# A change to a kernel

A Trainium2 kernel in raw Bass. Each change is traced through the code before it is run; then its result is given, and at the end why.

## The inputs

From the reference program:

~~~python
kernel_name = 'mk_conv_preact_d1_conv_nchw128_r4_7ad01b'
~~~

The reference program's inputs, by name, type and shape:

~~~text
x: float32 [32, 32, 110, 110]
L0_conv_conv_w: float32 [1, 32, 7, 7]
L0_conv_conv_b: float32 [1]
L0_conv_bn_g: float32 [1]
L0_conv_bn_b: float32 [1]
L0_conv_bn_m: float32 [1]
L0_conv_bn_v: float32 [1]
L0_conv_w_qkv: float32 [96, 32]
L0_conv_b_qkv: float32 [96]
L0_conv_w_o: float32 [32, 32]
L0_conv_b_o: float32 [32]
L0_conv_ln1_g: float32 [32]
L0_conv_ln1_b: float32 [32]
L0_conv_w1: float32 [64, 32]
L0_conv_b1: float32 [64]
L0_conv_w2: float32 [32, 64]
L0_conv_b2: float32 [32]
L0_conv_ln2_g: float32 [32]
L0_conv_ln2_b: float32 [32]
~~~

## The kernel

This version passes the check below. Parts that the changes do not touch are left out, as marked.

~~~python
import concourse.bass as bass
from concourse import mybir
from contextlib import ExitStack
def preact_conv_token_attention(
    nc, x, conv_w, conv_b, bn_g, bn_b, bn_m, bn_v, w_qkvT, b_qkv, w_oT, b_o, ln1_g, ln1_b,
    w1T, b1, w2T, b2, ln2_g, ln2_b, pos, const, out,
):
    f32, bf16, fp16, u32 = mybir.dt.float32, mybir.dt.bfloat16, mybir.dt.float16, mybir.dt.uint32
    ALU, ACT, AX = mybir.AluOpType, mybir.ActivationFunctionType, mybir.AxisListType.X
    B, C, H, _ = x.shape
    HW = H * H
    NB = 128 // C
    G = B // NB
    NH, HD = 8, C // 8
    K, HALF = 192, 96
# ... lines 16 to 22 stand in the diff
    TOPK_STEPS = 25
    table = [nc.dram_tensor(f"table{n}", [HW * NB, C], f32).ap() for n in range(TABLES)]
    table_jt = [t.rearrange("(j i b) c -> j i (b c)", j=H, b=NB) for t in table]
    conv_rows = nc.dram_tensor("conv_rows", [NB * KS, 7, 16, H], f32).ap()
    imp_flat = [nc.dram_tensor(f"imp_flat{n}", [NB * HW, 1], f32).ap() for n in range(2)]
    parts_dram = nc.dram_tensor("parts_dram", [G, 3, NB, H, H], bf16).ap()
    ctx = ExitStack()
    with ctx:
        def sb(name, shape, dt=f32):
            return ctx.enter_context(nc.sbuf_tensor(name, shape, dt))
        def pb(name, shape, dt=f32):
            return ctx.enter_context(nc.psum_tensor(name, shape, dt))
        counted = {}
        def raised(name, per=1, step=1):
            s = ctx.enter_context(nc.semaphore(name))
            counted[s.name] = per, step
            return s
        def upto(s, g, k=None):
            per, step = counted[s.name]
            return step * (per * g + (per if k is None else k + 1))
        NCONST = const.shape[1]
        cst = sb("cst", [128, NCONST])
        at = [0]
# ... lines 46 to 55 left out
        slot_col = take(HALF, 2)
# ... lines 57 to 84 left out
        mom = sb("mom", [128, G, 6])
# ... lines 86 to 108 left out
        jcol = yy[0:HALF].rearrange("p b j -> p (b j)").bitcast(bf16).rearrange("p (k j) -> p k j", j=H)
        col = sb("col", [HALF, 8])
# ... lines 111 to 138 left out
        sc = pb("sc", [128, 2, 512])
        pp = pb("pp", [128, 512])
        ms = pb("ms", [128, 512])
# ... lines 142 to 145 left out
        x_in = [[raised(f"x_in{p}_{c}", 1, 16) for c in range(XC)] for p in range(2)]
        xt_tr = raised("xt_tr", U)
        xt_cp = raised("xt_cp", U)
        tab_w = [raised(f"tab_w{i}", U // 2, 16) for i in range(2)]
        var_ok = raised("var_ok")
        rstd_ok = raised("rstd_ok")
        xn_ok = raised("xn_ok", XC)
        conv_ok = raised("conv_ok", 7)
# ... lines 154 to 201 left out
        t1_cp = raised("t1_cp")
        h_ok = raised("h_ok")
        h_cp = raised("h_cp")
        ff_ok = raised("ff_ok")
        v2_ok = raised("v2_ok")
        r2_ok = raised("r2_ok")
        t2_ok = raised("t2_ok")
        scat = raised("scat", 1, 8 * 16)
        rt_in = [raised(f"rt_in{i}", U // 4, 16) for i in range(4)]
        ib_in = [raised(f"ib_in{i}", U // 4, 16) for i in range(4)]
        rt_tr = raised("rt_tr", U)
        ib_ok = raised("ib_ok", U)
        wgt_ok = raised("wgt_ok", U)
        res_ok = raised("res_ok", U)
        fin_ok = raised("fin_ok", U)
# ... lines 217 to 229 stand in the diff
        loads = [0]
        @block.sync
        def _(sp):
            def load(dst, src):
# ... lines 234 to 241 stand in the diff
            load(cst[:], const)
            for c in range(XC):
                load_x(0, c)
            for b in range(NB):
                load(w_small[C * b:C * b + C], conv_w)
            sp.wait_ge(dve_set, upto(dve_set, 0, 0))
            for b in range(NB):
                q = slice(C * b, C * b + C)
                for n, w in enumerate((wq, wk, wv)):
                    load(w[q, q], w_qkvT[:, n * C:(n + 1) * C])
                load(wo[q, q], w_oT)
                load(w1[q, b // 2, 64 * (b % 2):64 * (b % 2) + 64], w1T)
                for n in range(2):
                    load(qk_bias[q, n:n + 1], b_qkv[n * C:(n + 1) * C].rearrange("(c o) -> c o", o=1))
            for b in range(2):
# ... lines 257 to 262 left out
            for c in range(XC):
                load_x(1, c)
            def table_out(g, u):
                if u == 0 and g >= TABLES:
                    for i in range(4):
                        sp.wait_ge(rt_in[i], upto(rt_in[i], g - TABLES))
                sp.wait_ge(xt_cp, upto(xt_cp, g, u))
                sp.dma_start(table_jt[g % TABLES][:, 4 * u:4 * u + ROWS[u], :], xt[:, u % 2, 0:ROWS[u], :]).then_inc(tab_w[u % 2], 16)
            def back_in(g, u):
                if u == 0:
                    sp.wait_ge(scat, upto(scat, g))
                    sp.wait_ge(parts_w, upto(parts_w, g))
                if u >= 4:
                    sp.wait_ge(rt_tr, upto(rt_tr, g, u - 4))
                    sp.wait_ge(ib_ok, upto(ib_ok, g, u - 4))
                elif g >= 1:
                    sp.wait_ge(rt_tr, upto(rt_tr, g - 1, U - 4 + u))
                    sp.wait_ge(ib_ok, upto(ib_ok, g - 1, U - 4 + u))
                nr = ROWS[u]
                sp.dma_start(rt[:, u % 4, 0:nr, :], table_jt[g % TABLES][:, 4 * u:4 * u + nr, :]).then_inc(rt_in[u % 4], 16)
                sp.dma_start(imp_b[:, u % 4, 0:nr * H],
                             parts_dram[g, :, :, 4 * u:4 * u + nr, :].rearrange("q b i j -> (q b) (i j)")
                             ).then_inc(ib_in[u % 4], 16)
            def out_store(g, u):
                sp.wait_ge(fin_ok, upto(fin_ok, g, u))
                og = out.rearrange("(g b) c h w -> g (b c) h w", b=NB)[g]
                nr = ROWS[u]
                sp.dma_start(og[:, 4 * u:4 * u + nr, :].rearrange("p i j -> p (i j)"),
                             res[:, u % 2, 0:nr * H]).then_inc(out_w[u % 2], 16)
            def round_out(g, t):
                sp.wait_ge(cv_cp, upto(cv_cp, g, t))
                if t == 0 and g:
                    sp.wait_ge(y7_in, upto(y7_in, g - 1))
                for q in range(4):
                    sp.dma_start(conv_rows[:, t, 4 * q:4 * q + 4, :].rearrange("p r j -> p (r j)"),
                                 cvr[32 * q:32 * q + NB * KS, t % 2, :]).then_inc(cv_w[t % 2], 16)
            def taps_in(g):
                for i in range(2):
                    sp.wait_ge(cv_w[i], upto(cv_w[i], g))
                if g:
                    sp.wait_ge(y_ok, upto(y_ok, g - 1))
                rows = conv_rows.rearrange("(b k) t r j -> k (t r) b j", k=KS)
                for ki in range(KS):
                    o = DIL * (ki - 3)
                    i0, i1 = max(0, -o), min(H, H - o)
                    sp.dma_start(y7[i0:i1, :, ki, :], rows[ki, i0 + o:i1 + o, :, :]).then_inc(y7_in, 16)
            def imp_out(g):
                sp.wait_ge(imp_ok, upto(imp_ok, g))
                if g >= 2:
                    sp.wait_ge(tok_in, upto(tok_in, g - 2))
                    sp.wait_ge(imp_in, upto(imp_in, g - 2))
                sp.dma_start(imp_flat[g % 2].rearrange("(b i j) o -> i b (j o)", b=NB, i=H), ge[:]).then_inc(imp_w, 16)
            def flat_load(g):
                sp.wait_ge(imp_w, upto(imp_w, g))
                if g:
                    sp.wait_ge(cnt_ok, upto(cnt_ok, g - 1))
                sp.dma_start(flat[:], imp_flat[g % 2].rearrange("(p f) o -> p (f o)", f=FL)).then_inc(flat_in, 16)
            def imp_load(g):
                if g:
                    sp.wait_ge(im_ok, upto(im_ok, g - 1))
                sp.dma_start(imp[:], imp_flat[g % 2].rearrange("(b i j) o -> i b (j o)", b=NB, i=H)).then_inc(imp_in, 16)
            def parts_out(g):
                sp.wait_ge(part_ok, upto(part_ok, g))
# ... lines 326 to 336 stand in the diff
                for g, n in at(s, BACK - 2):
                    for u in range(4):
# ... lines 339 to 346 stand in the diff
                    taps_in(g)
                for g, n in at(s, IMP_OUT):
                    imp_out(g)
                for g, n in at(s, FLAT):
                    flat_load(g)
                for g, n in at(s, IMP_IN):
                    imp_load(g)
                for g, n in at(s, PARTS_OUT):
                    parts_out(g)
            for i in range(2):
                sp.wait_ge(out_w[i], upto(out_w[i], G - 1))
        NL = loads[0]
        @block.tensor
        def _(pe):
            mm = nc.tensor.matmul
            def unit_in(g, u):
                for c in range(XC):
                    if 4 * (u - 1) + 3 < c * XROWS <= 4 * u + ROWS[u] - 1:
                        pe.wait_ge(x_in[g % 2][c], upto(x_in[g % 2][c], g // 2))
                if u:
                    pe.wait_ge(xt_cp, upto(xt_cp, g, u - 1))
                elif g:
                    pe.wait_ge(xt_cp, upto(xt_cp, g - 1))
# ... lines 370 to 387 stand in the diff
                    j0, j1 = max(0, -shift), min(H, H - shift)
# ... lines 389 to 395 stand in the diff
                for value in backed[-1:]:
                    pe.wait_ge(res_ok, value)
                pe.wait_ge(cnt_ok, upto(cnt_ok, g, k))
                mm(tr[0:100, COUNT + k:COUNT + k + 1], blk[:], cnt[:], start=True, stop=True).then_inc(cnt_sum, 1)
                searched.append(upto(small_rd, g, k))
            def unit_back(g, u):
                nr = ROWS[u]
                for value in backed[-1:]:
                    pe.wait_ge(res_ok, value)
                for value in searched[-1:]:
                    pe.wait_ge(small_rd, value)
                backed.append(upto(res_ok, g, u))
                pe.wait_ge(rt_in[u % 4], upto(rt_in[u % 4], g, u // 4))
                for r in range(nr):
                    last = nc.tensor.transpose(tr[:, H * r:H * r + H], rt[:, u % 4, r, :], ident[0:H, 0:H])
# ... lines 411 to 432 left out
            def pick(g):
                pe.wait_ge(hot_ok, upto(hot_ok, g))
                if g >= 1:
                    pe.wait_ge(e_ok, upto(e_ok, g - 1))
                for half in range(2):
                    for b in range(NB):
                        last = mm(sc[0:HALF, half, 112 * b:112 * b + 111], hot[:, b, HALF * half:HALF * half + HALF],
                                  cs[:, b, 0:111], start=True, stop=True)
                last.then_inc(pick_ok, 1)
            def moments_spread(g):
                pe.wait_ge(diag_ok, upto(diag_ok, g))
                mm(pp[0:HALF, 0:256], ones[:, 0:HALF], diag[:], start=True, stop=True).then_inc(rep_ok, 1)
            def tokens_turn(g):
                pe.wait_ge(tok_ok, upto(tok_ok, g))
                for half in range(2):
                    last = nc.tensor.transpose(pp[:, HALF * half:HALF * half + HALF],
                                               tok[:, NB * half:NB * half + NB, :].rearrange("p b c -> p (b c)"), ident[0:HALF, 0:HALF])
                last.then_inc(tokt_ok, 1)
            def project(g):
                pe.wait_ge(tokt_cp, upto(tokt_cp, g))
                mm(sc[:, 0, 0:K], wq[:], tok_t[:], start=True, stop=True)
                mm(sc[:, 1, 0:K], wk[:], tok_t[:], start=True, stop=True)
                for half in range(2):
                    last = mm(ms[0:HALF, 128 * half:128 * half + 128], tok_t[:, HALF * half:HALF * half + HALF], wv[:],
                              start=True, stop=True)
                last.then_inc(qkv_ok, 1)
            def scores(g, k):
                b, half, pair = k // 8, (k // 4) % 2, k % 4
                if k == 0:
                    pe.wait_ge(qk_cp, upto(qk_cp, g))
                if half == 0:
                    pe.wait_ge(qm_ok, upto(qm_ok, g, 4 * b + pair))
                if k >= 2:
                    pe.wait_ge(e_ok, upto(e_ok, g, k - 2))
                for h in range(2):
                    last = mm(sc[0:HALF, k % 2, K * h:K * h + K], qm[:, 2 * pair + h, HALF * half:HALF * half + HALF],
                              k_t[:], start=True, stop=True)
# ... lines 470 to 514 left out
                    last = nc.tensor.transpose(pp[:, HALF * half:HALF * half + HALF],
                                               ra[:, NB * half:NB * half + NB, :].rearrange("p b c -> p (b c)"), ident[0:HALF, 0:HALF])
                last.then_inc(t1_tr, 1)
            def feed_in(g):
                pe.wait_ge(t1_cp, upto(t1_cp, g))
                for pair in range(2):
                    last = mm(sc[:, 0, K * pair:K * pair + K], w1[:, pair, :], act_t[:], start=True, stop=True)
                last.then_inc(h_ok, 1)
            def feed_last(g):
                pe.wait_ge(h_cp, upto(h_cp, g))
                for half in range(2):
                    for pair in range(2):
                        last = mm(ms[0:HALF, 128 * half + 64 * pair:128 * half + 64 * pair + 64],
                                  hid[:, pair, HALF * half:HALF * half + HALF], w2[:], start=True, stop=True)
                last.then_inc(ff_ok, 1)
# ... lines 530 to 543 stand in the diff
                    spread(g, n)
                for g, n in at(s, SEARCH, TOPK_STEPS):
                    count(g, n)
                for g, n in at(s, MASKS):
# ... lines 548 to 559 stand in the diff
                    feed(g)
                for g, n in at(s, MIX + 4):
# ... lines 562 to 576 stand in the diff
        @block.scalar
        def _(act):
            mine = [0]
            A = nc.scalar.activation
            def link(ins):
                mine[0] += 1
                ins.then_inc(own["act"], 1)
                act.wait_ge(own["act"], mine[0])
            def unit_in(g, u):
                act.wait_ge(xt_tr, upto(xt_tr, g, u))
                if u >= 2:
                    act.wait_ge(tab_w[u % 2], upto(tab_w[u % 2], g, u // 2 - 1))
                elif g:
                    act.wait_ge(tab_w[u % 2], upto(tab_w[u % 2], g - 1))
                nr = ROWS[u]
                nc.scalar.copy(xt[:, u % 2, 0:nr, :].rearrange("p r c -> p (r c)"), xb[0:H, 0:128 * nr]).then_inc(xt_cp, 1)
            def round_copy(g, t):
                act.wait_ge(conv_ok, upto(conv_ok, g, t))
                if t >= 2:
                    act.wait_ge(cv_w[t % 2], upto(cv_w[t % 2], g, t // 2 - 1))
                elif g:
                    act.wait_ge(cv_w[t % 2], upto(cv_w[t % 2], g - 1))
                if t < 6:
                    nc.scalar.copy(cvr[:, t % 2, :], cv[:, 0:4 * H]).then_inc(cv_cp, 1)
                else:
                    link(nc.scalar.copy(cvr[96:128, 0, 0:2 * H], cv[96:128, 0:2 * H]))
                    nc.scalar.copy(cvr[0:96, 0, :], cv[0:96, 0:4 * H]).then_inc(cv_cp, 1)
# ... lines 604 to 619 left out
            def project(g):
                act.wait_ge(qkv_ok, upto(qkv_ok, g))
                if g:
                    act.wait_ge(qm_ok, upto(qm_ok, g - 1))
                    act.wait_ge(s_ok, upto(s_ok, g - 1))
                A(q_t[:], sc[:, 0, 0:K], ACT.Identity, scale=-HD ** -0.5, bias=qk_bias[:, 0:1]).then_inc(qk_cp, 1)
                A(k_t[:], sc[:, 1, 0:K], ACT.Identity, bias=qk_bias[:, 1:2]).then_inc(qk_cp, 1)
            def exps(g, k):
# ... lines 628 to 633 left out
                for h in range(2):
                    last = A(pr[:, unit % 2, 2 * pair + h, :], sc[0:HALF, k % 2, K * h:K * h + K], ACT.Exp,
# ... lines 636 to 648 left out
                if unit:
                    act.wait_ge(ot_tr, upto(ot_tr, g, unit - 1))
                elif g:
                    act.wait_ge(ot_tr, upto(ot_tr, g - 1))
                nc.scalar.copy(o_t[:], ms[:, 0:2 * HALF].rearrange("p (a q) -> p a q", a=2)).then_inc(ot_cp, 1)
            def mix(g):
                act.wait_ge(oa_tr, upto(oa_tr, g))
                nc.scalar.copy(act_t[:], pp[:, 0:K]).then_inc(oa_cp, 1)
            def feed(g):
                act.wait_ge(t1_tr, upto(t1_tr, g))
                nc.scalar.copy(act_t[:], pp[:, 0:K]).then_inc(t1_cp, 1)
            def feed_in(g):
                act.wait_ge(h_ok, upto(h_ok, g))
                A(hid.rearrange("p a q -> p (a q)"), sc[:, 0, 0:2 * K], ACT.Relu, bias=b1_col[:]).then_inc(h_cp, 1)
            act.wait_ge(ready, 16 * NL)
# ... lines 664 to 682 stand in the diff
                    turn(g, 2 * n + 1)
# ... lines 684 to 689 stand in the diff
                    feed(g)
                for g, n in at(s, MIX + 4):
                    feed_in(g)
                for g, n in at(s, EMBED + 2):
                    embed(g)
                for g, n in at(s, EMBED + 3):
                    project(g)
                for g, n in at(s, GELU):
                    importance(g)
        @block.gpsimd
        def _(pool):
            gp = nc.gpsimd
            mine = [0]
            def link(ins):
                mine[0] += 1
                ins.then_inc(own["pool"], 1)
                pool.wait_ge(own["pool"], mine[0])
            def normalise(g, c):
# ... lines 708 to 712 left out
                v = X[g % 2][:, c * XROWS:(c + 1) * XROWS, :].rearrange("p r j -> p (r j)")
                gp.tensor_scalar(v, v, mom[:, g, 3:4], mom[:, g, 2:3], ALU.add, ALU.mult).then_inc(xn_ok, 1)
# ... lines 715 to 724 left out
            def gather(g, k):
                if k == 0:
                    pool.wait_ge(idx_ok, upto(idx_ok, g))
                    for i in range(2):
                        pool.wait_ge(tab_w[i], upto(tab_w[i], g))
                    pool.wait_ge(imp_w, upto(imp_w, g))
                    if g:
                        pool.wait_ge(tok_ok, upto(tok_ok, g - 1))
                    if g >= 2:
                        pool.wait_ge(t2_ok, upto(t2_ok, g - 2))
                for dst, src, n in ((tok_x[:, g % 2, k, :], table[g % TABLES], 0), (tok_imp[:, k:k + 1], imp_flat[g % 2], 1),
                                    (tok_pos[:, k, :], pos, 2)):
                    gp.indirect_dma_start(dst, None, src, bass.IndirectOffsetOnAxis(ap=idx[:, g % 2, n, k:k + 1], axis=0)
                                          ).then_inc(tok_in, 16)
# ... lines 739 to 747 left out
            def finish(g, u):
                pool.wait_ge(res_ok, upto(res_ok, g, u))
                v = res[:, u % 2, 0:ROWS[u] * H]
                gp.tensor_scalar(v, v, 1.0, mom[:, g, 0:1], ALU.mult, ALU.add).then_inc(fin_ok, 1)
            def scatter(g, part):
                pool.wait_ge(t2_ok, upto(t2_ok, g))
                for k in range(4 * part, 4 * part + 4):
                    gp.indirect_dma_start(table[g % TABLES], bass.IndirectOffsetOnAxis(ap=idx[:, g % 2, 0, k:k + 1], axis=0),
# ... lines 756 to 758 left out
            gp.tensor_tensor(bn[:, 7:8], bn[:, 7:8], eps_col[0:H, 0:1], ALU.pow).then_inc(bn_rstd, 1)
            power_in = eps_col[0:HALF, 0:1].broadcast_to([HALF, 8])
            for s in SLOTS:
                for g, n in at(s, SCORES, 16):
                    if n % 4 >= 2 and n < 14:
                        for pair in (2 * (n % 2), 2 * (n % 2) + 1):
                            masked(g, n // 4 * 4 + 4 + pair)
                for g, n in at(s, BACK, U):
                    finish(g, n)
                for g, n in at(s, MIX + 2):
                    pool.wait_ge(v1_ok, upto(v1_ok, g))
                    gp.tensor_tensor(rs[:, 2, :], rs[:, 1, :], power_in, ALU.pow).then_inc(r1_ok, 1)
                for g, n in at(s, MIX + 6):
                    pool.wait_ge(v2_ok, upto(v2_ok, g))
                    gp.tensor_tensor(rs[:, 2, :], rs[:, 1, :], power_in, ALU.pow).then_inc(r2_ok, 1)
# ... lines 774 to 781 stand in the diff
                    for g, n in at(s, SPLIT[k]):
                        split(g, k)
                for c in range(XC):
                    for g, n in at(s, NORMAL[c]):
                        normalise(g, c)
        @block.vector
        def _(dve):
            v = nc.vector
            mine = [0]
            def post(ins):
                mine[0] += 1
                ins.then_inc(own["dve"], 1)
            def sync():
                dve.wait_ge(own["dve"], mine[0])
            def link(ins):
                post(ins)
                sync()
            def piece(g, n):
                if n >= 25:
                    return
                if n % 5 == 0:
                    dve.wait_ge(x_in[g % 2][n // 5], upto(x_in[g % 2][n // 5], g // 2))
                post(v.bn_stats(stats[:, n, :], X[g % 2][:].rearrange("p i j -> p (i j)")[:, n * FL:(n + 1) * FL]))
            def moments(g):
# ... lines 806 to 808 left out
                v.tensor_scalar(mom[:, g, 4:5], mom[:, g, 1:2], EPS, None, ALU.add).then_inc(var_ok, 1)
            def count(g, k):
# ... lines 811 to 813 left out
                v.tensor_scalar(junk[:], flat[:], th[:, 0:1], None, ALU.is_ge, ALU.add, accum_out=cnt[:]).then_inc(cnt_ok, 1)
            def refine(g, k):
# ... lines 816 to 819 left out
                if k < TOPK_STEPS - 2:
                    link(v.scalar_tensor_tensor(th[:, 0:1], th[:, 1:2], -step / 2, th[:, 0:1], op0=ALU.add, op1=ALU.add))
                elif k == TOPK_STEPS - 2:
                    link(v.scalar_tensor_tensor(th[:, 2:3], th[:, 1:2], -step, th[:, 0:1], op0=ALU.add, op1=ALU.add))
                    link(v.tensor_scalar(th[:, 0:1], th[:, 2:3], step / 2, None, ALU.add))
                else:
                    link(v.tensor_tensor(th[:, 3:4], th[:, 1:2], th[:, 2:3], ALU.add))
            def find_first(g):
                v.tensor_scalar(tsel[:], first_chunk, th[:, 3:4], None, ALU.mult).then_inc(tsel_ok, 1)
            def find_masks(g):
# ... lines 830 to 835 left out
                for b in range(NB):
                    post(v.tensor_scalar(gt[:, b], imp[:, b], tb[:, b:b + 1], None, ALU.is_gt))
                    post(v.tensor_scalar(eq[:, b], imp[:, b], tb[:, b:b + 1], None, ALU.is_equal))
                sync()
                for b in range(NB):
                    post(v.tensor_tensor_scan(cg[:, b], gt[:, b], zrow[:], 0.0, ALU.add, ALU.add))
                    post(v.tensor_tensor_scan(ce[:, b], eq[:, b], zrow[:], 0.0, ALU.add, ALU.add))
                sync()
                link(v.tensor_copy(tot[:, 0:NB], cg[:, :, H - 1]))
                v.tensor_copy(tot[:, NB:2 * NB], ce[:, :, H - 1]).then_inc(tot_ok, 1)
            def find_ranks(g):
                dve.wait_ge(off_ok, upto(off_ok, g))
                post(v.tensor_copy(off[:, 0:8], tr[0:H, OFFS:OFFS + 8]))
                v.tensor_scalar(off[:, 8:12], tr[0:H, TOTS:TOTS + 4], -1.0, float(K), ALU.mult, ALU.add).then_inc(small_rd, 1)
                dve.wait_ge(small_rd, upto(small_rd, g))
                for b in range(NB):
                    post(v.tensor_scalar(ce[:, b], ce[:, b], off[:, 4 + b:5 + b], off[:, 8 + b:9 + b], ALU.add, ALU.min))
                post(v.tensor_tensor(off[:, 12:16], off[:, 4:8], off[:, 8:12], ALU.min))
                sync()
                for b in range(NB):
                    post(v.scalar_tensor_tensor(cs[:, b, 0:H], cg[:, b], off[:, b:b + 1], ce[:, b], op0=ALU.add, op1=ALU.add))
# ... lines 857 to 862 stand in the diff
                for b in range(NB - 1):
                    post(v.scalar_tensor_tensor(hot[:, b], iota_k, startend[:, NB + b:NB + b + 1], hot_a[:, b],
                                                op0=ALU.is_lt, op1=ALU.mult))
                v.scalar_tensor_tensor(hot[:, NB - 1], iota_k, startend[:, 2 * NB - 1:2 * NB], hot_a[:, NB - 1],
                                       op0=ALU.is_lt, op1=ALU.mult).then_inc(hot_ok, 1)
            def find_rest(g):
                post(v.tensor_tensor(gt[:, :, 1:H], cs[:, :, 1:H], cs[:, :, 0:H - 1], ALU.subtract))
                post(v.tensor_tensor(gt[:, :, 0], cs[:, :, 0], startend[:, 0:NB], ALU.subtract))
# ... lines 871 to 883 stand in the diff
                    rows = sc[0:HALF, half, 0:448].rearrange("p (b j) -> p b j", j=112)[:, :, 110]
                    post(v.scalar_tensor_tensor(pixf[:, 2, ks], rows, float(H), col[:, ks], op0=ALU.mult, op1=ALU.add))
                    post(v.scalar_tensor_tensor(pixf[:, 0, ks], col[:, ks], float(H), rows, op0=ALU.mult, op1=ALU.add))
                sync()
                post(v.scalar_tensor_tensor(pixf[:, 0], pixf[:, 0], float(NB), tab_base, op0=ALU.mult, op1=ALU.add))
                post(v.tensor_tensor(pixf[:, 1], pixf[:, 2], imp_base, ALU.add))
                sync()
                if g >= 2:
                    dve.wait_ge(scat, upto(scat, g - 2))
                v.tensor_copy(idx[:, g % 2], pixf[:]).then_inc(idx_ok, 1)
            def importance_sum(g, n):
                if n == 0:
                    dve.wait_ge(y7_in, upto(y7_in, g))
                b = slice(2 * n, 2 * n + 2)
                v.reduce_sum(yy[:, b], y7[:, b].rearrange("p b k j -> p b j k"), AX).then_inc(y_ok, 1)
            def importance(g, n):
# ... lines 900 to 902 left out
                link(v.tensor_scalar(yy[:, b], ge[:, b], 1.0, None, ALU.add))
                v.reciprocal(ge[:, b], yy[:, b]).then_inc(imp_ok, 1)
            def diagonals(g):
                post(v.tensor_scalar(diag[:, 0:128], ident, mom[:, g, 0:1], None, ALU.mult))
                v.tensor_scalar(diag[:, 128:256], ident, mom[:, g, 2:3], None, ALU.mult).then_inc(diag_ok, 1)
            def embed(g):
# ... lines 909 to 912 left out
                for half in range(2):
                    ks = slice(NB * half, NB * half + NB)
                    post(v.tensor_tensor(tok[:, ks], tok_x[:, g % 2, ks], m, ALU.subtract))
                sync()
                for half in range(2):
                    ks = slice(NB * half, NB * half + NB)
                    post(v.tensor_tensor(tok[:, ks], tok[:, ks], r, ALU.mult))
                sync()
                link(v.tensor_tensor(tok[:], tok[:], tok_imp[:].unsqueeze(2).to_broadcast([HALF, 8, C]), ALU.mult))
                v.tensor_tensor(tok[:], tok[:], tok_pos[:], ALU.add).then_inc(tok_ok, 1)
            def value_rows(g):
                dve.wait_ge(qkv_ok, upto(qkv_ok, g))
                for half in range(2):
                    last = v.tensor_tensor(vpad[:, half, :, 0:HD],
                                           ms[0:HALF, 128 * half:128 * half + 128].rearrange("p (h d) -> p h d", d=HD),
                                           rep[:, 0].rearrange("p b (h d) -> p (b h) d", d=HD), ALU.add)
                    if half == 0:
                        post(last)
                last.then_inc(v_cp, 1)
            def least_of(g, k):
                dve.wait_ge(s_ok, upto(s_ok, g, k))
                if k >= 2:
                    dve.wait_ge(e_ok, upto(e_ok, g, k - 2))
                elif g:
                    dve.wait_ge(e_ok, upto(e_ok, g - 1))
                v.tensor_reduce(least[:, k % 2], sc[0:HALF, k % 2, 0:2 * K].rearrange("p (h q) -> p h q", q=K),
                                AX, ALU.min).then_inc(least_ok, 1)
# ... lines 940 to 948 left out
            def norm_first(y, bias, res_in, out_v):
                for half in range(2):
                    post(v.tensor_tensor(out_v[:, halves[half]], y[:, halves[half]], rep[:, bias], ALU.add))
                sync()
                link(v.tensor_tensor(out_v[:], out_v[:], res_in[:], ALU.add))
# ... lines 954 to 958 left out
                return v.tensor_scalar(rs[:, 1, :], rs[:, 3, :], 1.0 / C, EPS, ALU.mult, ALU.add)
            def norm_last(gain, shift, out_v):
                link(v.tensor_tensor(out_v[:], out_v[:], rs[:, 2, :].unsqueeze(2).to_broadcast([HALF, 8, C]), ALU.mult))
                for half in range(2):
                    post(v.tensor_tensor(out_v[:, halves[half]], out_v[:, halves[half]], rep[:, gain], ALU.mult))
                sync()
                post(v.tensor_tensor(out_v[:, halves[0]], out_v[:, halves[0]], rep[:, shift], ALU.add))
                return v.tensor_tensor(out_v[:, halves[1]], out_v[:, halves[1]], rep[:, shift], ALU.add)
# ... lines 967 to 976 left out
            for w in (ms, w_conv, wq, wk, wv, wo, w1, w2, y7, vpad, zrow, cvr):
                post(v.memset(w[:], 0.0))
            post(v.memset(eps_col[:, 0:1], -0.5))
            post(v.memset(eps_col[:, 1:2], 1.0))
            sync()
            v.memset(vpad[:, :, :, HD:HD + 1], 1.0).then_inc(dve_set, 1)
            dve.wait_ge(ready, 16 * NL)
            for b in range(NB):
                q = slice(C * b, C * b + C)
                post(v.tensor_copy(w_conv[q, :, KS * b:KS * b + KS], w_small[q]))
            post(v.tensor_copy(blk[:], blk_f))
            post(v.tensor_copy(bones[:], bones_f))
            for b in range(NB):
                post(v.tensor_copy(cs[:, b, 110:111], row_col))
            link(v.tensor_scalar(bn[:, 7:8], bn[:, 4:5], EPS, None, ALU.add))
            link(v.tensor_scalar(bn[:, 6:7], bn[:, 0:1], bn[:, 3:4], None, ALU.subtract))
            v.memset(rs[:], 0.0).then_inc(dve_set, 1)
            dve.wait_ge(bn_rstd, upto(bn_rstd, 0))
            link(v.tensor_tensor(bn[:, 5:6], bn[:, 1:2], bn[:, 7:8], ALU.mult))
            link(v.tensor_scalar(bn[:, 6:7], bn[:, 6:7], bn[:, 5:6], bn[:, 2:3], ALU.mult, ALU.add))
# ... lines 997 to 1014 stand in the diff
                for g, n in at(s, SUM, 2):
                    importance_sum(g, n)
                for g, n in at(s, GELU + 1, 2):
                    importance(g, n)
                for g, n in at(s, MASKS - 1):
                    find_first(g)
                for g, n in at(s, MASKS):
# ... lines 1022 to 1029 stand in the diff
                for g, n in at(s, EMBED):
                    diagonals(g)
                for g, n in at(s, EMBED + 1):
                    embed(g)
                for g, n in at(s, EMBED + 3):
                    value_rows(g)
                for g, n in at(s, MIX + 1):
                    dve.wait_ge(wo_ok, upto(wo_ok, g))
                    norm_first(y, 1, tok, ra).then_inc(v1_ok, 1)
                for g, n in at(s, MIX + 2):
                    dve.wait_ge(r1_ok, upto(r1_ok, g))
                    norm_last(2, 3, ra).then_inc(t1_ok, 1)
                for g, n in at(s, MIX + 5):
                    dve.wait_ge(ff_ok, upto(ff_ok, g))
                    norm_first(y, 4, ra, rb).then_inc(v2_ok, 1)
                for g, n in at(s, MIX + 6):
# ... lines 1046 to 1052 stand in the diff
    def wide(a):
        a = np.asarray(a, np.float32)
        return np.concatenate([a, np.zeros((128 - a.shape[0], a.shape[1]), np.float32)])
    p = np.arange(128)
    rows = np.arange(H)
    c100 = np.arange(100)
    slots = np.arange(96)
    return np.concatenate([wide(a) for a in (
        np.eye(128), np.ones((128, 128)), rows[:, None] < rows[None, :], c100[:, None] // 25 == c100[None, :] // 25,
        (p[:, None] // (C // NH)) == np.arange(NB * NH)[None, :], np.tile(np.arange(K), (H, 1)),
        np.stack([slots, slots + 96], 1), rows[:, None], c100[:, None] == 25 * np.arange(NB)[None, :],
        np.tile(np.tile(np.arange(NB), 2), (96, 1)), np.tile(np.tile(np.arange(NB), 2) * H * H, (96, 1)),
        np.arange(12)[:, None] % NB == p[None, :] // C,
    )], axis=1).astype(np.float32)
def positions(seq_len, dim):
# ... lines 1068 to 1074 left out
def kernel(**inputs):
# ... lines 1076 to 1080 left out
    B, C, H, _ = a["x"].shape
# ... lines 1082 to 1097 left out
~~~

## The check

Each version is built for the chip and then run in the instruction-level simulator with its race detector on. The run must end, and the outputs must be finite and agree with the reference within bounds. A version can fail by a data race, a semaphore race, a deadlock, NaN or inf, wrong values, a read of memory that it has not written, or a refusal by the build. The simulator fills memory that was never written with NaN and refuses most reads of bytes that still belong to an earlier tile.

## Change 1, to the kernel above

~~~diff
--- before.py
+++ after.py
@@ -16,7 +16,7 @@
     KS, DIL = 7, 5
     U = 28
     ROWS = [4] * 27 + [2]
-    TABLES = 6
+    TABLES = 7
     XC, XROWS = 5, H // 5
     FCH, FL = 25, HW // 25
     EPS = 1e-5
@@ -217,13 +217,13 @@
         out_w = [raised(f"out_w{i}", U // 2, 16) for i in range(2)]
         own = {e: ctx.enter_context(nc.semaphore(f"own_{e}")) for e in ("dve", "act", "pool")}
         block = ctx.enter_context(nc.Block())
-        LOAD, INTO, NORMAL = -28, -17, (-3, -1, 1, 5, 9)
+        LOAD, INTO, NORMAL = (-48, -44, -36, -32, -28), -31, (-3, -1, 1, 5, 9)
         TAPS, SUM, GELU, IMP_OUT, FLAT = 29, 31, 33, 36, 37
-        SEARCH, IMP_IN, MASKS, RANKS, INDEX = 39, 59, 64, 65, 67
-        GATHER, REST, SPLIT, PARTS_OUT = 68, 69, (77, 83, 86), 87
-        EMBED, SCORES, TURN, VALUES = 75, 79, 81, 83
-        MIX, SCATTER, BACK = 99, 106, 111
-        SLOTS = range(LOAD, U * G + BACK)
+        SEARCH, IMP_IN, MASKS, RANKS, PICK, INDEX = 39, 59, 64, 65, 67, 68
+        GATHER, REST, SPLIT, PARTS_OUT = 70, 71, (79, 85, 88), 89
+        EMBED, SCORES, TURN, VALUES = 76, 80, 82, 84
+        MIX, SCATTER, BACK = 101, 108, 113
+        SLOTS = range(LOAD[0], U * G + BACK)
         def at(slot, first, n=1):
             g, k = (slot - first) // U, (slot - first) % U
             return [(g, k)] if k < n and 0 <= g < G else []
@@ -234,8 +234,8 @@
                 sp.dma_start(dst, src).then_inc(ready, 16)
                 loads[0] += 1
             def load_x(g, c):
-                if g >= 2 and c == 0:
-                    sp.wait_ge(conv_ok, upto(conv_ok, g - 2))
+                if g >= 2:
+                    sp.wait_ge(conv_ok, upto(conv_ok, g - 2, (XROWS * c + XROWS - 1) // 16))
                 xs = x.rearrange("(g b) c h w -> g (b c) h w", b=NB)[g]
                 r = slice(c * XROWS, (c + 1) * XROWS)
                 sp.dma_start(X[g % 2][:, r, :], xs[:, r, :]).then_inc(x_in[g % 2][c], 16)
@@ -326,11 +326,12 @@
                 sp.dma_start(parts_dram[g].rearrange("q b i j -> i (q b) j"),
                              parts[:].rearrange("p q b j -> p (q b) j")).then_inc(parts_w, 16)
             for s in SLOTS:
-                for g, n in at(s, LOAD, 2 * XC):
-                    if g >= 2 and n % 2 == 0:
-                        load_x(g, n // 2)
-                for g, n in at(s, INTO, 14):
-                    table_out(g, 2 * n)
+                for c in range(XC):
+                    for g, n in at(s, LOAD[c]):
+                        if g >= 2:
+                            load_x(g, c)
+                for g, n in at(s, INTO, U):
+                    table_out(g, n)
                 for g, n in at(s, 3, 25):
                     if n % 4 == 0:
                         round_out(g, n // 4)
@@ -339,8 +340,6 @@
                         back_in(g, u)
                 for g, n in at(s, BACK + 1, U - 4):
                     back_in(g, n + 4)
-                for g, n in at(s, INTO, 14):
-                    table_out(g, 2 * n + 1)
                 for g, n in at(s, BACK, U):
                     out_store(g, n)
                 for g, n in at(s, TAPS):
@@ -370,18 +369,18 @@
                 for r in range(ROWS[u]):
                     last = nc.tensor.transpose(xb[0:H, 128 * r:128 * r + 128], X[g % 2][:, 4 * u + r, :], ident)
                 last.then_inc(xt_tr, 1)
-            def conv_part(g, n):
+            def conv_part(g, n, first, last_m):
                 t, part = n // 4, n % 4
                 for c in range(XC):
-                    if part == 0 and 16 * t - 1 < c * XROWS <= 16 * t + 15:
+                    if part == 0 and first == 0 and 16 * t - 1 < c * XROWS <= 16 * t + 15:
                         pe.wait_ge(xn_ok, upto(xn_ok, g, c))
-                if part == 0:
+                if part == 0 and first == 0:
                     if t:
                         pe.wait_ge(cv_cp, upto(cv_cp, g, t - 1))
                     elif g:
                         pe.wait_ge(cv_cp, upto(cv_cp, g - 1))
                 order = [3, 0, 1, 2, 4, 5, 6]
-                for m in range(7 * part, 7 * part + 7):
+                for m in range(7 * part + first, 7 * part + last_m):
                     kj, q = order[m // 4], m % 4
                     u = 4 * t + q
                     shift, nr = DIL * (kj - 3), ROWS[u]
@@ -389,7 +388,7 @@
                     o = cv[32 * q:32 * q + 32, 0:nr * H].rearrange("p (r j) -> p r j", j=H)
                     last = mm(o[:, :, j0:j1], w_conv[:, kj, :], X[g % 2][:, 4 * u:4 * u + nr, j0 + shift:j1 + shift],
                               start=m < 4, stop=m >= 24, skip_group_check=True)
-                if part == 3:
+                if part == 3 and last_m == 7:
                     last.then_inc(conv_ok, 1)
             searched, backed = [], []
             def count(g, k):
@@ -530,14 +529,14 @@
             pe.wait_ge(ready, 16 * NL)
             pe.wait_ge(dve_set, upto(dve_set, 0))
             for s in SLOTS:
-                for g, n in at(s, INTO, 14):
-                    unit_in(g, 2 * n)
+                for g, n in at(s, INTO, U):
+                    unit_in(g, n)
                 for g, n in at(s, BACK, U):
                     unit_back(g, n)
-                for g, n in at(s, 0, U):
-                    conv_part(g, n)
                 for g, n in at(s, SCORES, 16):
                     scores(g, 2 * n)
+                for g, n in at(s, 0, U):
+                    conv_part(g, n, 0, 4)
                 for g, n in at(s, TURN, 16):
                     turn(g, 2 * n)
                 for g, n in at(s, BACK - 1, U):
@@ -548,12 +547,6 @@
                     thresholds(g)
                 for g, n in at(s, RANKS):
                     offsets(g)
-                for g, n in at(s, EMBED + 1):
-                    moments_spread(g)
-                for g, n in at(s, EMBED + 2):
-                    tokens_turn(g)
-                for g, n in at(s, EMBED + 3):
-                    project(g)
                 for g, n in at(s, MIX + 1):
                     mix_out(g)
                 for g, n in at(s, MIX + 3):
@@ -562,15 +555,21 @@
                     feed_in(g)
                 for g, n in at(s, MIX + 5):
                     feed_last(g)
-                for g, n in at(s, INTO, 14):
-                    unit_in(g, 2 * n + 1)
+                for g, n in at(s, EMBED + 1):
+                    moments_spread(g)
+                for g, n in at(s, EMBED + 2):
+                    tokens_turn(g)
+                for g, n in at(s, EMBED + 3):
+                    project(g)
                 for g, n in at(s, SCORES, 16):
                     scores(g, 2 * n + 1)
+                for g, n in at(s, 0, U):
+                    conv_part(g, n, 4, 7)
                 for g, n in at(s, TURN, 16):
                     turn(g, 2 * n + 1)
                 for g, n in at(s, VALUES, 16):
                     (values_turn if n % 2 else values)(g, n // 2)
-                for g, n in at(s, RANKS + 1):
+                for g, n in at(s, PICK):
                     pick(g)
                 for g, n in at(s, MIX):
                     mix(g)
@@ -664,19 +663,14 @@
             act.wait_ge(dve_set, upto(dve_set, 0))
             link(nc.scalar.mul(qk_bias[:, 0:1], qk_bias[:, 0:1], -HD ** -0.5))
             for s in SLOTS:
-                for g, n in at(s, INTO, 14):
-                    unit_in(g, 2 * n)
-                for g, n in at(s, 0, U):
-                    if n % 4 == 3:
-                        round_copy(g, n // 4)
+                for g, n in at(s, INTO, U):
+                    unit_in(g, n)
                 for g, n in at(s, SCORES, 16):
                     exps(g, 2 * n)
                 for g, n in at(s, TURN, 16):
                     turn(g, 2 * n)
                 for g, n in at(s, BACK - 1, U):
                     unit_back(g, n)
-                for g, n in at(s, INTO, 14):
-                    unit_in(g, 2 * n + 1)
                 for g, n in at(s, SCORES, 16):
                     exps(g, 2 * n + 1)
                 for g, n in at(s, TURN, 16):
@@ -684,6 +678,9 @@
                 for g, n in at(s, VALUES, 16):
                     if n % 2 == 0:
                         values(g, n // 2)
+                for g, n in at(s, 0, U):
+                    if n % 4 == 3:
+                        round_copy(g, n // 4)
                 for g, n in at(s, MIX):
                     mix(g)
                 for g, n in at(s, MIX + 3):
@@ -774,8 +771,9 @@
                 for g, n in at(s, EMBED + 3):
                     for j in range(4):
                         masked(g, j)
-                for g, n in at(s, GATHER, 8):
-                    gather(g, n)
+                for g, n in at(s, GATHER, 7):
+                    for k in (0, 1) if n == 0 else (n + 1,):
+                        gather(g, k)
                 for g, n in at(s, SCATTER, 2):
                     scatter(g, n)
                 for k in range(3):
@@ -857,6 +855,8 @@
                 post(v.tensor_tensor(startend[:, 0:NB], off[:, 0:4], off[:, 12:16], ALU.add))
                 sync()
                 post(v.tensor_copy(startend[:, NB:2 * NB], cs[:, :, H - 1]))
+            def find_hot(g):
+                sync()
                 for b in range(NB):
                     post(v.tensor_scalar(hot_a[:, b], iota_k, startend[:, b:b + 1], None, ALU.is_ge))
                 sync()
@@ -871,13 +871,14 @@
                 sync()
                 v.scalar_tensor_tensor(im[:].rearrange("p b j -> p (b j)"), gt[:].rearrange("p b j -> p (b j)"), 0.5,
                                        imp[:].rearrange("p b j -> p (b j)"), op0=ALU.is_lt, op1=ALU.mult).then_inc(im_ok, 1)
-            def find_index(g):
+            def find_index(g, half):
                 dve.wait_ge(pick_ok, upto(pick_ok, g))
-                for half in range(2):
-                    for b in range(NB):
-                        k = NB * half + b
-                        post(v.tensor_scalar(jcol[:, k], sc[0:HALF, half, 112 * b:112 * b + H], slot_col[:, half:half + 1], None,
-                                             ALU.is_le, ALU.add, accum_out=col[:, k:k + 1]))
+                for b in range(NB):
+                    k = NB * half + b
+                    post(v.tensor_scalar(jcol[:, k], sc[0:HALF, half, 112 * b:112 * b + H], slot_col[:, half:half + 1], None,
+                                         ALU.is_le, ALU.add, accum_out=col[:, k:k + 1]))
+                if half == 0:
+                    return
                 sync()
                 for half in range(2):
                     ks = slice(NB * half, NB * half + NB)
@@ -997,18 +998,16 @@
             for s in SLOTS:
                 for g, n in at(s, SEARCH, TOPK_STEPS):
                     count(g, n)
-                for g, n in at(s, INTO, 14):
-                    piece(g, 2 * n)
+                for g, n in at(s, SCORES, 16):
+                    least_of(g, 2 * n)
                 for g, n in at(s, BACK, U):
                     unit_back(g, n)
-                for g, n in at(s, SCORES, 16):
-                    least_of(g, 2 * n)
-                for g, n in at(s, INTO, 14):
-                    piece(g, 2 * n + 1)
                 for g, n in at(s, SEARCH, TOPK_STEPS):
                     refine(g, n)
                 for g, n in at(s, SCORES, 16):
                     least_of(g, 2 * n + 1)
+                for g, n in at(s, INTO, U):
+                    piece(g, n)
                 for g, n in at(s, VALUES, 16):
                     if n % 2:
                         values(g, n // 2)
@@ -1022,8 +1021,10 @@
                     find_masks(g)
                 for g, n in at(s, RANKS):
                     find_ranks(g)
-                for g, n in at(s, INDEX):
-                    find_index(g)
+                for g, n in at(s, RANKS + 1):
+                    find_hot(g)
+                for g, n in at(s, INDEX, 2):
+                    find_index(g, n)
                 for g, n in at(s, REST):
                     find_rest(g)
                 y = ms[0:HALF, 0:256].rearrange("p (k c) -> p k c", c=C)
@@ -1046,7 +1047,7 @@
                     dve.wait_ge(r2_ok, upto(r2_ok, g))
                     link(norm_last(5, 6, rb))
                     v.tensor_tensor(rb[:], rb[:], tok_x[:, g % 2], ALU.add).then_inc(t2_ok, 1)
-                for g, n in at(s, INTO + 13):
+                for g, n in at(s, INTO + U - 1):
                     moments(g)
 def constants(H, C, NB, NH, K):
     import numpy as np
~~~

### Trace

**1. Hunks in order.**
- `TABLES` goes from 6 to 7 (DRAM tables).
- `LOAD` becomes five slots, `INTO` -31, and INDEX to BACK move by one or two; `SLOTS` starts at -48.
- `load_x` waits on `conv_ok` per chunk.
- SP: one load per slot, and `table_out` once per slot.
- PE: `conv_part` is split 0–4 / 4–7, `unit_in` once per slot, scores before conv, `moments_spread`/`tokens_turn`/`project` after `feed_last`, `pick` at PICK.
- ACT: `unit_in` once per slot, `round_copy` after values.
- Pool: gather takes 7 slots.
- DVE: `find_hot` is split off, `find_index` takes two slots, `piece` once per slot, `moments` at INTO+U-1.

**2. Table reuse.** `table_out(g,0)` is at 28g-31 and waits `rt_in` of g-7. The last `back_in` of g-7 is at 28(g-7)+114+23 = 28g-59. Six tables would have put it at 28g-31, later in the same SP slot, so seven are needed and they close it.

**3. X reload.** Does `load_x` overwrite rows the conv still reads? H is 110 and XROWS 22. The rounds waited for are (22c+21)//16 = 1, 2, 4, 5, 6, and round t reads rows 16t to 16t+15, with only columns shifted. Chunk 0 (rows 0–21) ends in round 1 and chunk 2 (44–65) in round 4. Those rounds finish at n = 7, 11, 19, 23, 27, so 28g-49, -45, -37, -33, -29. The loads stand at -48, -44, -36, -32, -28, each one slot later. `unit_in` and `bn_stats` of g-2 precede `normalise`, which precedes conv through `xn_ok`. No cycle and no early overwrite.

**4. Units in.** `unit_in(g,u)` is at 28g-31+u. Row 22 belongs to u=5 (slot -26), row 88 to u=22 (slot -9), both after their loads. PE waits `xt_cp` of u-1 from the ACT slot before, and ACT waits `tab_w` of u-2. For u=0 the previous group ended at 28g-32. `moments(g-1)` at 28g-32 precedes `piece(g,0)` at 28g-31; its `bn_aggr` lines are left out, but the printed var step reads `mom`. The last piece, 24, is at -7, and `moments` at -4 comes before NORMAL at -3.

**5. Conv split.** For part 0 the first half is m=0..3, all with `start=m < 4`, one per quadrant; the second is m=4..6. Part 3 gives 21..24, then 25..27, and only the latter increments `conv_ok`. Together each part covers 7 values. `round_copy` at slot 4t+3 needs the second half of that slot, and the next first half at 4t+4 waits `cv_cp(t)`. PE work before that half does not wait on ACT work behind `round_copy` in the printed lines. SP `round_out(t)` in the same slot sits after `table_out`, so the chain runs on.

**6. Selection.** `find_hot` (66) syncs, then writes `hot`. `pick` (67) waits `hot_ok` and all `e_ok` of g-1, whose last scores are at 95-28=67, earlier in the PE slot. `find_index` reads `sc` at 68 and 69; half 0 only posts, and half 1 posts then syncs, so the `col` reads are safe. `jcol` lies on `yy`, used at slots 3 to 7 mod 28, while 68 and 69 are 12 and 13. The next `sc` writer is `feed_in(g-1)` at 77, behind `t1_ok` from DVE slot 75.

**7. Gather.** n=0 gives k 0 and 1; n=1..6 gives 2..7, ending at 76, before DVE embed at 77. `idx_ok` comes at 69. Eight calls remain, so the `tok_in` count is kept.

**8. MIX against the next EMBED.** Old: MIX 99, next EMBED+1..+3 at 104..106, which is MIX+5..+7. New: MIX 101, next EMBED+1..+3 at 105..107, which is MIX+4..+6. So the tail of g and the head of g+1 are one slot closer.
- `pp`: `moments_spread(g+1)` at 105 now follows `feed_in(g)`, which waited `t1_cp`, so ACT has emptied `pp`.
- `sc`: `project(g+1)` at 107 follows `feed_last(g)` at 106, which waited `h_cp`.
- `ms`: `feed_last(g)` writes `ms[0:HALF, 0:256]`. DVE reads it at MIX+5 = 106 in `norm_first(y, 4, ra, rb)`. `project(g+1)` writes `ms[0:HALF, 128 * half...]` at 107.

**9. What orders that read before that write?** `project` has one wait, `tokt_cp(g+1)`. It comes from the ACT copy at 106, behind `tokens_turn` on PE at 106, behind `tok_ok(g+1)`. That last one is raised by DVE embed at 105, one slot before `norm_first(g)` on the same queue. This chain does not cover the read, and `v2_ok` is not waited on by `project`.

Other PE waits on DVE may cover it. In a middle group, count(g+2) at 107 has k = 107-56-39 = 12. It waits `cnt_ok`, raised at the head of DVE slot 107, after `norm_first` has synced its two reads. That closes every g with g+2 < G.

**10. The last transition, g = G-2.** There is no group G, so no count; conv and `unit_in` are absent too. Scores of G-1 start at 108. What remains is `unit_back(G-3, n)` on PE at 107, n = 107+28-113 = 22. It waits `backed[-1:]`, which is `res_ok` of n=21, since 22 is appended afterwards. DVE raises n=21 in slot 106, and there `unit_back` stands above the MIX+5 loop. So that value can be reached before `norm_first` reads `ms`.

In the old schedule the read was in slot 104 and `project` in 106, whose `unit_back` waited the `res_ok` of slot 105, after the read. The closer spacing removed that cover.

**11. Could an unseen path close it?** `spread` at 107 (unit 23) is left out. A wait there on `res_ok` of 22 would close the gap; a wait on ACT's earlier copy would not. ACT embed's lines are left out as well. On SP, `back_in` for u=22 was issued at 104, so `rt_in` carries nothing from DVE 106. Pool's `v2_ok` wait at 107 feeds nothing PE needs by then.

The PSUM page of the Trainium skill says engines must be semaphore-guarded by bank and quadrant, because hardware does not arbitrate a TensorE write against a VectorE read. PE and DVE are independent queues, so probable timing is no order.

**12. Weighing.** Table, X, conv, index and gather changes close. The open place is `ms` between `norm_first(G-2)` and `project(G-1)`: no printed wait orders them, and the detector should report an unordered read and write of one bank. No deadlock was found. The forecast is a data race; the doubt is a wait inside the omitted `spread` or ACT `embed`.

Verdict before the run: it fails with a data race (chance of passing: 36 in 100).

### Result

The version failed with a data race.

~~~text
PsumBankConflict: PSUM bank conflict (core 0): PE WRITE(ms) and the earlier DVE READ(ms) both use PSUM bank 7, partitions 0-31, and nothing orders them: the earlier instruction is DVE instruction #2156 and engine PE is only synchronized with DVE instructions through #2154.
Prior Instruction I-21276 : DVE TensorTensor out=[dt.float32@rb_set+128:[[256, 96], [1, 128]]] in=[dt.float32@ms_set+128:[[512, 96], [1, 128]], dt.float32@rep_set+512:[[896, 96], [1, 128]]] op=AluOpType.add  update:S[own_dve]++1
Current Instruction I-10839 :  PE Matmult out=[dt.float32@ms_set:[[512, 96], [1, 128]]] in=[dt.float32@wv_set:[[128, 128], [1, 128]], dt.float32@tok_t_set:[[192, 128], [1, 96]]] start_tensor_calc=True stop_tensor_calc=True tile_size=(128, 128) tile_position=(0, 0) 
~~~

## Trying a fix

Steps 8 to 10 found this fault: DVE #2156 is the second-half add of `norm_first(y, 4, ra, rb)`, reading `ms`; the PE write is `project` with `wv`. PE is synchronized only through #2154. `project` must wait for `v2_ok` of the previous group, raised after those reads.

~~~diff
--- before.py
+++ after.py
@@ -450,4 +450,6 @@
             def project(g):
                 pe.wait_ge(tokt_cp, upto(tokt_cp, g))
+                if g:
+                    pe.wait_ge(v2_ok, upto(v2_ok, g - 1))
                 mm(sc[:, 0, 0:K], wq[:], tok_t[:], start=True, stop=True)
                 mm(sc[:, 1, 0:K], wk[:], tok_t[:], start=True, stop=True)
~~~

`v2_ok` rises on the instruction `norm_first` returns, after `sync()` covers both `ms` reads, so the write is ordered in every transition. DVE reaches it in slot 106 and needs only `ff_ok` from PE there, while `project` stands at 107: no cycle. The increments are all on DVE in order, and no count changes. The remaining risk is a second race, perhaps in left-out lines, hidden by this early stop; a pass is more likely than not. Chance of passing: 80 in 100.

The patched version passed the check.

The passing run confirms that the `v2_ok` wait closes the reported gap; the patched version was not run on a chip. It cures the fault. As placed, it also holds back the two `sc` products, which do not touch `ms`, so in the last transition, where no `count` wait already holds them back, their overlap with the previous group's `norm_first` is given up. "needs only `ff_ok` from PE there" fits that call alone: DVE slot 106 also runs `unit_back`, whose lines are left out, so the claim of no cycle rested partly on them; the passing run, which ended, bears it out.

## Why change 1 failed

The rule is the Trainium skill's, on its PSUM page: two engines on one bank and quadrant need a semaphore even for different columns. Before the change the wider spacing protected the pair: in the last transition, likely the failing one, `unit_back`'s `res_ok` wait reached a DVE slot after the read. Hardware does not arbitrate and raises `PSUM_COLLISION`, so a chip is exposed if the two overlap; not run.

The trace in hindsight. The forecast was right. Steps 8 to 10 decided it and hold; recounted, k = 107-56-39 = 12 and n = 107+28-113 = 22.

Steps 11 and 12 left doubt over left-out lines, ACT `embed` and `spread`. "nothing orders them" settles both: neither supplied the missing order. The choice of the last transition remains likely, since no group is printed. The patched version passed with the one wait that step 9 found missing, on `v2_ok` in `project`.

To carry over. When a schedule shift brings one group's tail nearer to the next group's head, check that accesses by two engines to one PSUM bank and quadrant are still ordered by semaphore waits, direct or through a chain, and test the last groups, where waits of later groups that covered the pair by chance no longer exist.
